# A change to a kernel

A Trainium2 kernel in Tile for eight cores. Each change is traced through the code before it is run; then its result is given, and at the end why.

## The inputs

From the reference program:

~~~python
kernel_name = 'mk_xattn_ffn_d1_seqx_r4_a1f975'
~~~

The reference program's inputs, by name, type and shape, before any split over the cores:

~~~text
x: bfloat16 [4, 512, 512]
ctx_1024: bfloat16 [4, 512, 256]
L0_xattn_Wq: bfloat16 [512, 512]
L0_xattn_bq: bfloat16 [512]
L0_xattn_Wk: bfloat16 [256, 512]
L0_xattn_bk: bfloat16 [512]
L0_xattn_Wv: bfloat16 [256, 512]
L0_xattn_bv: bfloat16 [512]
L0_xattn_Wkv_dca: bfloat16 [256, 1024]
L0_xattn_bkv_dca: bfloat16 [1024]
L0_xattn_qn_w: bfloat16 [32]
L0_xattn_qn_b: bfloat16 [32]
L0_xattn_kn_w: bfloat16 [32]
L0_xattn_kn_b: bfloat16 [32]
L0_xattn_kn_dca_w: bfloat16 [32]
L0_xattn_kn_dca_b: bfloat16 [32]
L0_xattn_Wo: bfloat16 [512, 512]
L0_xattn_bo: bfloat16 [512]
L0_ffn_gate_w: bfloat16 [64, 512]
L0_ffn_w_gate: bfloat16 [64, 352, 512]
L0_ffn_w_up: bfloat16 [64, 352, 512]
L0_ffn_w_down: bfloat16 [64, 512, 352]
L0_ffn_sh_gate: bfloat16 [704, 512]
L0_ffn_sh_up: bfloat16 [704, 512]
L0_ffn_sh_down: bfloat16 [512, 704]
~~~

## The kernel

This version passes the check below. Parts that the changes do not touch are left out, as marked.

~~~python
from contextlib import ExitStack
import concourse.bass as bass
from concourse import mybir
from concourse.masks import make_identity
BF = mybir.dt.bfloat16
F32 = mybir.dt.float32
I32 = mybir.dt.int32
ALU = mybir.AluOpType
ACTF = mybir.ActivationFunctionType
AX = mybir.AxisListType
RG = [list(range(8))]
CORES = ("core_a", "core_b", "hbm")
D, H, HD, NK, NDCA = 512, 16, 32, 496, 16
NE, F, CAP, FS = 8, 352, 384, 704
NT = 16
FT = [0, 128, F - 128]
# ... lines 17 to 26 left out
def kernel(tc, ins, outs):
    nc = tc.nc
    out = outs[0]
    V, S, G, PE = nc.vector, nc.scalar, nc.gpsimd, nc.tensor
    A = {k.replace("L0_xattn_", "").replace("L0_ffn_", ""): v for k, v in ins.items()}
    ydram = nc.dram_tensor("ydram", [2048 + CAP, D], BF, kind="Internal")
    xall = nc.dram_tensor("xall", [2048, D], BF, kind="Internal")
    with ExitStack() as es:
        cst = es.enter_context(tc.sbuf_pool(name="cst", bufs=1))
        wts = es.enter_context(tc.sbuf_pool(name="wts", bufs=1))
        ptr = es.enter_context(tc.psum_pool(name="ptr", bufs=2))
        S.preload_act_table_set("natural_log_exp_and_others")
        pid = V.partition_id()
        p1 = es.enter_context(ExitStack())
        at = p1.enter_context(tc.sbuf_pool(name="at", bufs=1))
        tmp = p1.enter_context(tc.sbuf_pool(name="tmp", bufs=2))
        brow = at.tile([1, 3072], BF, name="brow")
        def load_bias(eng, nm, o, n):
            eng.dma_start(out=brow[:, o:o + n], in_=A[nm][:].unsqueeze(0))
        cT = at.tile([128, 2, 512], BF, name="cT")
        nc.sync.dma_start_transpose(out=cT[:], in_=A["ctx_1024"][0, :, :])
        wkT = at.tile([128, 8, 256], BF, name="wkT")
        nc.sync.dma_start_transpose(out=wkT[:, 0:4, :], in_=A["Wk"][:, :])
        nc.sync.dma_start_transpose(out=wkT[:, 4:8, :], in_=A["Wv"][:, :])
        xb = at.tile([128, 2, D], BF, name="xb")
        nc.scalar.dma_start(out=xb[:], in_=A["x"][0, :, :].rearrange("(a p) d -> p a d", p=128))
        load_bias(nc.scalar, "bk", 512, 512)
        load_bias(nc.scalar, "bv", 1024, 512)
        wqT = at.tile([128, 4, 512], BF, name="wqT")
        nc.sync.dma_start_transpose(out=wqT[:], in_=A["Wq"][:, :])
        load_bias(nc.scalar, "bq", 0, 512)
        load_bias(nc.scalar, "bkv_dca", 1536, 1024)
        wkv = at.tile([128, 2, 2, D], BF, name="wkv")
        nc.sync.dma_start(out=wkv[:, :, 0, :], in_=A["Wk"][:, :].rearrange("(a p) d -> p a d", p=128))
        nc.sync.dma_start(out=wkv[:, :, 1, :], in_=A["Wv"][:, :].rearrange("(a p) d -> p a d", p=128))
        aff0 = at.tile([6, 32], BF, name="aff0")
        for i, nm in enumerate(("qn_w", "qn_b", "kn_w", "kn_b", "kn_dca_w", "kn_dca_b")):
            nc.gpsimd.dma_start(out=aff0[i:i + 1, :], in_=A[nm][:].unsqueeze(0))
        wdkT = at.tile([128, 4, 256], BF, name="wdkT")
        nc.sync.dma_start_transpose(out=wdkT[:], in_=A["Wkv_dca"][:, 0:512])
        wdc = at.tile([128, 2, 1024], BF, name="wdc")
        nc.sync.dma_start(out=wdc[:, :, 512:1024], in_=A["Wkv_dca"][:, 512:1024].rearrange("(a p) d -> p a d", p=128))
        ident = cst.tile([128, 128], BF, name="ident")
        make_identity(nc, ident[:])
        cmat = at.tile([128, 128], BF, name="cmat")
        G.memset(cmat[:], 0.0)
        for r in range(4):
            G.memset(cmat[32 * r:32 * r + 32, 32 * r:32 * r + 32], -1.0 / HD)
        G.affine_select(out=cmat[:], in_=cmat[:], compare_op=ALU.not_equal, fill=1.0 - 1.0 / HD, base=0, pattern=[[-1, 128]], channel_multiplier=1)
        selk = at.tile([128, 64], BF, name="selk")
        G.memset(selk[:], 0.0)
        G.tensor_copy(selk[0:32, 0:32], cmat[0:32, 0:32])
        G.tensor_copy(selk[64:96, 32:64], cmat[64:96, 64:96])
        ones = cst.tile([128, 128], BF, name="ones")
        V.memset(ones[:], 1.0)
        epsc = cst.tile([128, 2], F32, name="epsc")
        V.memset(epsc[:, 0:1], 1e-5)
        V.memset(epsc[:, 1:2], 1e-6)
        hmn = at.tile([128, 128], BF, name="hmn")
        V.memset(hmn[:], 0.0)
        for r in range(4):
            V.memset(hmn[32 * r:32 * r + 32, 32 * r:32 * r + 32], 1.0 / HD)
        qm = at.tile([128, 4, 4, 256], BF, name="qm")
        V.memset(qm[:], 0.0)
        selj = cst.tile([16, 8, 16], BF, name="selj")
        G.memset(selj[:], 1.0)
        G.affine_select(out=selj[:], in_=selj[:], compare_op=ALU.is_equal, fill=0.0, base=0, pattern=[[0, 8], [1, 16]], channel_multiplier=-1)
        bmask = cst.tile([128, 8, 32], BF, name="bmask")
        G.memset(bmask[:], 1.0)
        G.affine_select(out=bmask[:], in_=bmask[:], compare_op=ALU.is_ge, fill=0.0, base=0, pattern=[[-16, 8], [0, 32]], channel_multiplier=1)
        G.affine_select(out=bmask[:], in_=bmask[:], compare_op=ALU.is_ge, fill=0.0, base=15, pattern=[[16, 8], [0, 32]], channel_multiplier=-1)
        wgT = wts.tile([128, 4, NE * F], BF, name="wgT")
        wuT = wts.tile([128, 4, NE * F], BF, name="wuT")
        wdT = wts.tile([128, 3, NE, D], BF, name="wdT")
        shT = wts.tile([128, 2, 4, FS], BF, name="shT")
        sdT = wts.tile([128, 6, D], BF, name="sdT")
        def load_weights():
            for i, nm in enumerate(("sh_gate", "sh_up")):
                nc.sync.dma_start_transpose(out=shT[:, i, :, :], in_=A[nm][:, :])
            nc.sync.dma_start_transpose(out=sdT[:, 0:5, :], in_=A["sh_down"][:, 0:640])
            nc.sync.dma_start_transpose(out=sdT[:, 5:6, :], in_=A["sh_down"][:, FS - 128:FS])
            for h in range(2):
                for nm, dst in (("w_gate", wgT), ("w_up", wuT)):
                    n = NE * F // 2
                    src = A[nm][:, :, :].flatten_outer_dims()
                    nc.sync.dma_start_transpose(out=dst[:, :, h * n:(h + 1) * n], in_=src[h * n:(h + 1) * n, :])
                src = A["w_down"][:, :, :].flatten_outer_dims()[h * 2048:(h + 1) * 2048, :]
                dv = wdT[:].rearrange("p m e d -> p m (e d)")[:, :, h * 2048:(h + 1) * 2048]
                nc.sync.dma_start_transpose(out=dv[:, 0:2, :], in_=src[:, 0:256])
                nc.sync.dma_start_transpose(out=dv[:, 2:3, :], in_=src[:, F - 128:F])
            G.memset(wdT[0:32, 2, :, :], 0.0)
            G.memset(sdT[0:64, 5, :], 0.0)
        wo = at.tile([128, 4, D], BF, name="wo")
        nc.sync.dma_start(out=wo[:], in_=A["Wo"][:, :].rearrange("(a p) d -> p a d", p=128))
        load_bias(nc.sync, "bo", 2560, 512)
        gT = at.tile([128, 4, 64], BF, name="gT")
        nc.sync.dma_start_transpose(out=gT[:], in_=A["gate_w"][:, :])
        load_weights()
        zero = cst.tile([128, 1, D], BF, name="zero")
        G.memset(zero[:], 0.0)
        def row_norm(dst, src, eps, f32dst=None):
            st = tmp.tile([128, 2, 6], F32, name="st")
            mv = tmp.tile([128, 2, 2], F32, name="mv")
            for a in range(2):
                V.bn_stats(st[:, a, :], src[:, a, :])
                V.bn_aggr(mv[:, a, :], st[:, a, :])
            rs = tmp.tile([128, 2], F32, name="rs")
            ve = tmp.tile([128, 2], F32, name="ve")
            S.activation(ve[:], mv[:, :, 1], ACTF.Ln, bias=epsc[:, 0:1])
            S.activation(rs[:], ve[:], ACTF.Exp, scale=-0.5)
            for a in range(2):
                V.tensor_scalar(dst[:, a, :], src[:, a, :], mv[:, a, 0:1], rs[:, a:a + 1], ALU.subtract, ALU.mult)
        def transpose_rows(dst, src, k0=0):
            ps = ptr.tile([128, 4, 256], BF, name="tr")
            for a in range(2):
# ... lines 142 to 341 stand in the diff
        iot = cst.tile([128, 128], BF, name="iot")
        G.iota(iot[:], pattern=[[1, 128]], base=0, channel_multiplier=0, allow_small_or_imprecise_dtypes=True)
        pcol = cst.tile([128, 1], F32, name="pcol")
        G.iota(pcol[:], pattern=[[0, 1]], base=0, channel_multiplier=1, allow_small_or_imprecise_dtypes=True)
        tcon = cst.tile([128, NT, NE, 3], BF, name="tcon")
        G.iota(tcon[:].rearrange("p t e j -> p t (e j)"), pattern=[[1, NT], [0, NE * 3]], base=1, channel_multiplier=0, allow_small_or_imprecise_dtypes=True)
        jcon = cst.tile([128, 1, 3], F32, name="jcon")
        G.iota(jcon[:, 0, :], pattern=[[1, 3]], base=0, channel_multiplier=0, allow_small_or_imprecise_dtypes=True)
        dumo = cst.tile([128, 3], F32, name="dumo")
# ... lines 351 to 369 stand in the diff
            ps = pb.tile([128, 4, 256], F32, name="big")
            for kt in range(4):
                PE.matmul(ps[:, kt, :], kT[:, h // 4, kt * 128:(kt + 1) * 128], qm[:, h // 4, h % 4, :], start=True, stop=True)
            ptl = tmp.tile([128, 4, 256], BF, name="ptl")
            S.activation(ptl[:], ps[:], ACTF.Exp)
            next(side, None)
            if prev is not None:
                if prev[1] % 8 == 0:
                    po = [pb.tile([128, 8, HD + 1], F32, name="sm") for _ in range(2)]
                pv_head(po, *prev)
                if prev[1] % 8 == 7:
                    finish(po, prev[1] // 8)
            prev = (ptl, h)
        for _ in side:
            pass
        px = []
        for a in range(2):
            p_ = ptr.tile([128, 512], F32, name="tr")
# ... lines 388 to 395 stand in the diff
            with tc.For_i(0, H) as h:
                qh = qf[:, bass.ds(h, 1), :].rearrange("p o t -> p (o t)")
                kb = kT[:, bass.ds(h // 4, 1), :].rearrange("p o t -> p (o t)")
                nm = tmp.tile([128, 2], BF, name="mx")
                ps = pb.tile([128, 2, 512], F32, name="big")
                for a in range(2):
                    PE.matmul(ps[:, a, 0:NK], qh[:, a * 128:(a + 1) * 128], kb[:, 0:NK], start=True, stop=True)
                V.tensor_reduce(nm[:], ps[:, :, 0:NK], AX.X, ALU.max, negate=True)
                pst = pb.tile([1, 256], BF, name="big")
                for a in range(2):
                    PE.transpose(pst[:, a * 128:(a + 1) * 128], nm[:, a:a + 1], ident[:])
                nmT = tmp.tile([1, 256], BF, name="nmT")
                V.tensor_copy(nmT[:], pst[:])
                ps = pb.tile([128, 4, 256], F32, name="big")
                for kt in range(4):
                    PE.matmul(ps[:, kt, :], kb[:, kt * 128:(kt + 1) * 128], qh, start=True, stop=False)
                    PE.matmul(ps[:, kt, :], ones[0:1, :], nmT[:], start=False, stop=True)
                ptl = tmp.tile([128, 4, 256], BF, name="ptl")
                S.activation(ptl[:], ps[:], ACTF.Exp)
                pn = pb.tile([128, 2, HD + 1], F32, name="sm")
                for a in range(2):
                    for kt in range(4):
                        np_ = 128 if kt < 3 else NK - 384
                        PE.matmul(pn[:, a, :], ptl[:np_, kt, a * 128:(a + 1) * 128], vsb[:np_, kt, bass.ds(h, 1), :].rearrange("p o t -> p (o t)"), start=(kt == 0), stop=(kt == 3))
                rz = tmp.tile([128, 2], F32, name="rz2")
                V.reciprocal(rz[:], pn[:, :, HD])
                for a in range(2):
                    V.scalar_tensor_tensor(ctx[:, a, bass.ds(h * HD, HD)], pn[:, a, 0:HD], rz[:, a:a + 1], cxd[:, a, bass.ds(h * HD, HD)], ALU.mult, ALU.add)
        order = es.enter_context(ExitStack())
        order.enter_context(tc.manual_schedule(engines={mybir.EngineType.PE, mybir.EngineType.DVE, mybir.EngineType.Activation}))
        cxT = at.tile([128, 4, 256], BF, name="xaT")
        x1 = wts.tile([128, 2, D], F32, name="x1")
        xn = at.tile([128, 2, D], F32, name="wdc")
        xh = wts.tile([128, 2, D], BF, name="xh")
        xl = at.tile([128, 2, D], BF, name="xl")
        xhT = wts.tile([128, 4, 256], BF, name="xhT")
        xlT = at.tile([128, 4, 256], BF, name="xa")
        w2 = wts.tile([128, 2, 64], BF, name="w2")
        st = tmp.tile([128, 2, 6], F32, name="st")
        mv = tmp.tile([128, 2, 2], F32, name="mv")
        rs = tmp.tile([128, 2], F32, name="rs")
        nb = tmp.tile([128, 2], F32, name="nb")
        pts = []
        for a in range(2):
            pst = pb.tile([128, 4, 128], BF, name="big")
            for k in range(4):
                PE.transpose(pst[:, k, :], ctx[:, a, k * 128:(k + 1) * 128], ident[:])
            pts.append(pst)
        V.tensor_copy(cxT[:, :, 0:128], pts[0][:])
        S.copy(cxT[:, :, 128:256], pts[1][:])
        for a in range(2):
            aa = slice(a * 128, (a + 1) * 128)
            for k in range(4):
                PE.matmul(px[a][:], cxT[:, k, aa], wo[:, k, :], start=False, stop=(k == 3), skip_group_check=True)
        for a in range(2):
            V.bn_stats(st[:, a, :], px[a][:])
            V.bn_aggr(mv[:, a, :], st[:, a, :])
            S.activation(rs[:, a:a + 1], mv[:, a, 1:2], ACTF.Ln, bias=epsc[:, 0:1])
            S.activation(rs[:, a:a + 1], rs[:, a:a + 1], ACTF.Exp, scale=-0.5)
        for a in range(2):
            V.scalar_tensor_tensor(nb[:, a:a + 1], mv[:, a, 0:1], -1.0, rs[:, a:a + 1], ALU.mult, ALU.mult)
            V.tensor_scalar(xh[:, a, :], px[a][:], mv[:, a, 0:1], rs[:, a:a + 1], ALU.subtract, ALU.mult)
            S.activation(xn[:, a, :], px[a][:], ACTF.Identity, bias=nb[:, a:a + 1], scale=rs[:, a:a + 1])
        wall = wts.tile([128, 8, 2, 64], BF, name="wall")
        with tc.collective(replica_groups=RG, shared_outs=[xall[:], wall[:]], sems=2) as cc:
            rx, rw = cc.sems
            cc.remote_dma_broadcast_einops(xall[:].rearrange("(r a p) d -> r p a d", p=128, a=2), xh[:], remote_sem=rx, repeat="R p a d -> S R p a d")
            pl = pb.tile([128, 2, 64], F32, name="sm")
            for a in range(2):
                V.tensor_tensor(xl[:, a, :], xn[:, a, :], xh[:, a, :], ALU.subtract)
            pts = []
            for a in range(2):
                pst = pb.tile([128, 2, 4, 128], BF, name="big")
                for i, src in enumerate((xh, xl)):
                    for k in range(4):
                        PE.transpose(pst[:, i, k, :], src[:, a, k * 128:(k + 1) * 128], ident[:])
                pts.append(pst)
            for a in range(2):
                aa = slice(a * 128, (a + 1) * 128)
                V.tensor_copy(xhT[:, :, aa], pts[a][:, 0])
                S.copy(xlT[:, :, aa], pts[a][:, 1])
            for a in range(2):
                aa = slice(a * 128, (a + 1) * 128)
                for i, t in enumerate((xhT, xlT)):
# ... lines 480 to 482 left out
            for f in range(2):
                pg = pb.tile([128, 2, 512], F32, name="big")
# ... lines 485 to 488 left out
            m8 = tmp.tile([128, 2, 8], F32, name="m8")
            nmx = tmp.tile([128, 2], F32, name="nmx")
            e = tmp.tile([128, 2, 64], F32, name="e")
            zz = tmp.tile([128, 2], F32, name="zz")
            em = tmp.tile([128, 2, 64], F32, name="em")
            s6 = tmp.tile([128, 2], F32, name="s6")
            for a in range(2):
                V.max(m8[:, a, :], pl[:, a, :])
                V.tensor_scalar_mul(nmx[:, a:a + 1], m8[:, a, 0:1], -1.0)
                S.activation(e[:, a, :], pl[:, a, :], ACTF.Exp, bias=nmx[:, a:a + 1], accum_out=zz[:, a:a + 1])
            V.tensor_scalar_max(e[:], e[:], 1e-30)
            for a in range(2):
                V.scalar_tensor_tensor(em[:, a, :], pl[:, a, :], m8[:, a, 5:6], e[:, a, :], ALU.is_ge, ALU.mult, accum_out=s6[:, a:a + 1])
            dn = tmp.tile([128, 2], F32, name="dn")
            V.scalar_tensor_tensor(dn[:], zz[:], 1e-20, s6[:], ALU.mult, ALU.add)
            rn = tmp.tile([128, 2], F32, name="rn")
            V.reciprocal(rn[:], dn[:])
            V.tensor_tensor(w2[:], em[:], rn[:].unsqueeze(2).to_broadcast([128, 2, 64]), ALU.mult)
            cc.remote_dma_broadcast_einops(wall[:], w2[:], remote_sem=rw, repeat="R p a f -> S p R a f")
            for a in range(2):
                S.copy(x1[:, a, :], px[a][:])
            for f in range(2):
                sg = wts.tile([128, 256], BF, name=f"esg{f}")
                S.activation(sg[:], early[f][:, 0, :256], ACTF.Silu)
# ... lines 513 to 519 left out
        V.tensor_scalar(mk[:], wc[:], 0.0, None, ALU.is_gt)
        zer2 = wts.tile([128, 1, D], BF, name="zer2")
        V.memset(zer2[:], 0.0)
        nc.sync.dma_start(out=ydram[:].rearrange("(a p) d -> p a d", p=128), in_=zer2[:].to_broadcast([128, 19, D]))
        for f in range(2):
            V.tensor_tensor(hs[:, f, :], early[f][0][:, :256], early[f][1][:], ALU.mult)
        p1.close()
        ls = es.enter_context(tc.sbuf_pool(name="ls", bufs=1, reuse_waits="tile"))
        lt = es.enter_context(tc.sbuf_pool(name="lt", bufs=2, reuse_waits="tile"))
        lg_ = es.enter_context(tc.sbuf_pool(name="lg_", bufs=4, reuse_waits="tile"))
        pgu = es.enter_context(tc.psum_pool(name="pgu", bufs=1, reuse_waits="tile"))
# ... lines 531 to 540 left out
        for i in range(2):
            V.memset(gts[i][:, 256:], 0.0)
            V.memset(uts[i][:, 256:], 0.0)
            G.memset(hts[i][:], 0.0)
# ... lines 545 to 548 left out
        base = ls.tile([128, 2, D], F32, name="base")
        smul = {}
        def shared_gate_up(f):
# ... lines 552 to 558 left out
            S.activation(sg[:, :256], pg[:, :256], ACTF.Silu)
            smul[f] = (pu, sg)
        def shared_mul(f):
            pu, sg = smul[f]
            V.tensor_tensor(hs[:, f, :], pu[:, :256], sg[:, :256], ALU.mult)
        def shared_down(a):
# ... lines 565 to 567 left out
            V.tensor_tensor(base[:, a, :], po_[:], x1[:, a, :], ALU.add)
# ... lines 569 to 571 left out
        def one_hot(e, mm=True):
            if e not in ohd:
                oh = lt.tile([128, NT, 64, 2], BF, name="oh")
                V.tensor_tensor(oh[:], iot[:].rearrange("p (s b) -> p s b", b=2).unsqueeze(1).to_broadcast([128, NT, 64, 2]),
                                pmd[:, :, e, :].unsqueeze(2).to_broadcast([128, NT, 64, 2]), ALU.is_equal)
# ... lines 577 to 603 left out
        pp = ptr.tile([128, NT, NE], F32, name="tr")
# ... lines 605 to 642 left out
        pc = ptr.tile([1, NE], F32, name="tr")
# ... lines 644 to 660 left out
            ps = ptr.tile([128, 4, 256], BF, name="tr")
# ... lines 662 to 665 left out
            ps = ptr.tile([128, 4, 128], BF, name="tr")
# ... lines 667 to 677 left out
        def gate_up(e, m):
# ... lines 679 to 681 left out
            c0 = e * F + FT[m]
# ... lines 683 to 737 left out
        for i in range(14):
            pw = ptr.tile([128, 512], F32, name="tr")
# ... lines 740 to 747 left out
        with tc.collective(replica_groups=RG, shared_outs=[y8[:], fall[:]], sems=8) as cc:
            sem = cc.sems
            for i, (a, c) in enumerate(pieces):
                cc.remote_dma_broadcast_einops(y8[:, a, :, c], yv[a][:, :, c], remote_sem=sem[i], rearrange="R S p d -> S p R d")
            for i, (a, c) in enumerate(pieces):
# ... lines 753 to 757 left out
                cc.remote_dma_broadcast_einops(fall[:, a, :, c], fin[:, a, c], remote_sem=sem[4 + i], repeat="R p d -> S p R d")
# ... lines 759 to 763 left out
~~~

## The check

Each version is built for the chip and then run in the instruction-level simulator with its race detector on. The run must end, and the outputs must be finite and agree with the reference within bounds. A version can fail by a data race, a semaphore race, a deadlock, NaN or inf, wrong values, a read of memory that it has not written, or a refusal by the build. The simulator fills memory that was never written with NaN and refuses most reads of bytes that still belong to an earlier tile. Tile gives a tile its slot at its first write; tiles of one tag take their slots in the order in which the code first writes them, while other ready work may be reordered; a deadlock over slots is found when the kernel is built.

## Change 1, to the kernel above

~~~diff
--- before.py
+++ after.py
@@ -142,200 +142,6 @@
                 for k in range(4):
                     PE.transpose(ps[:, k, a * 128:(a + 1) * 128], src[:, a, k * 128:(k + 1) * 128], ident[:])
             V.tensor_copy(dst[:], ps[:])
-        pk_ctx = es.enter_context(ExitStack())
-        pk = pk_ctx.enter_context(tc.psum_pool(name="pk", bufs=3))
-        def evac(i, dst, src):
-            if i % 2:
-                V.tensor_copy(dst, src)
-            else:
-                S.copy(dst, src)
-        wkv5 = wkv[:].rearrange("p a f (h t d) -> p a (f h) t d", t=2, d=HD)
-        bkv5 = brow[:, 512:1536].rearrange("o (h t d) -> o h t d", t=2, d=HD)
-        wkc = at.tile([128, 2, H, HD], BF, name="wkc")
-        for k in range(2):
-            ps = pk.tile([128, 512], F32, name="pr")
-            for i in range(8):
-                PE.matmul(ps[:, i * 64:(i + 1) * 64], wkT[:, i, k * 128:(k + 1) * 128], selk[:], start=True, stop=True)
-            evac(k, wkc[:, k, :, :].rearrange("p h d -> p (h d)"), ps[:])
-        bcol = at.tile([128, 12], BF, name="bcol")
-        def bias_cols(c0, rows):
-            ps = ptr.tile([128, 4], F32, name="tr")
-            for i, r in enumerate(rows):
-                PE.matmul(ps[:, i:i + 1], r, ones[0:1, 0:1], start=True, stop=True)
-            V.tensor_copy(bcol[:, c0:c0 + 4], ps[:])
-        bkk = at.tile([1, H, HD], BF, name="bkk")
-        V.tensor_copy(bkk[:], bkv5[:, :, 0, :])
-        bias_cols(0, [bkk[:, 4 * b:4 * b + 4, :] for b in range(4)])
-        xa = at.tile([128, 2, D], BF, name="xa")
-        row_norm(xa, xb, 1e-5)
-        xaT = at.tile([128, 4, 256], BF, name="xaT")
-        transpose_rows(xaT, xa)
-        wqc = at.tile([128, 4, D], BF, name="wq")
-        for k in range(4):
-            ps = pk.tile([128, 512], F32, name="pr" if k % 2 else "va")
-            for b in range(4):
-                PE.matmul(ps[:, b * 128:(b + 1) * 128], wqT[:, b, k * 128:(k + 1) * 128], cmat[:], start=True, stop=True)
-            evac(k, wqc[:, k, :], ps[:])
-        bias_cols(4, [brow[:, b * 128:(b + 1) * 128] for b in range(4)])
-        aff4 = at.tile([6, 4, 32], BF, name="aff4")
-        V.tensor_copy(aff4[:], aff0[:].unsqueeze(1).to_broadcast([6, 4, 32]))
-        psa = ptr.tile([128, 6], BF, name="tr")
-        PE.transpose(psa[:], aff4[:].rearrange("p a b -> p (a b)"), ident[:6, :6])
-        aff = at.tile([128, 6], F32, name="aff")
-        V.tensor_copy(aff[:], psa[:])
-        sc = float(HD) ** -0.5
-        V.tensor_scalar_mul(aff[:, 0:2], aff[:, 0:2], sc)
-        vsb = at.tile([128, 4, H, HD + 1], BF, name="vsb")
-        G.memset(vsb[:, :, :, HD:HD + 1], 1.0)
-        kT = at.tile([128, 4, 512], BF, name="kT")
-        G.memset(kT[:, :, NK:512], 0.0)
-        def head_norm(dst, ps, pv, n, ac):
-            sq = tmp.tile([128, 512], BF, name="hsq")
-            S.square(sq[:, :n], ps)
-            PE.matmul(pv, hmn[:], sq[:, :n], start=True, stop=True)
-            rs = tmp.tile([128, 512], F32, name="hrs")
-            S.activation(rs[:, :n], pv, ACTF.Ln, bias=epsc[:, 1:2])
-            S.activation(rs[:, :n], rs[:, :n], ACTF.Exp, scale=-0.5)
-            kn = tmp.tile([128, 512], BF, name="hkn")
-            V.scalar_tensor_tensor(kn[:, :n], ps, aff[:, ac:ac + 1], rs[:, :n], ALU.mult, ALU.mult)
-            return kn
-        qT = at.tile([128, 4, 256], BF, name="qT")
-        def k_block(b):
-            ps = pk.tile([128, 512], F32, name="pr")
-            pv = pk.tile([128, 512], F32, name="va")
-            for k in range(2):
-                PE.matmul(ps[:], wkc[:, k, 4 * b:4 * b + 4, :], cT[:, k, :], start=(k == 0), stop=False)
-            PE.matmul(ps[:], cmat[:], bcol[:, b:b + 1].to_broadcast([128, 512]), start=False, stop=True)
-            kn = head_norm(None, ps[:], pv[:], 512, 2)
-            V.tensor_scalar(kT[:, b, 0:NK], kn[:, 0:NK], aff[:, 3:4], None, ALU.add)
-        def q_block(b2):
-            ps = pk.tile([128, 512], F32, name="pr")
-            pv = pk.tile([128, 512], F32, name="va")
-            for j in range(2):
-                b = b2 * 2 + j
-                o = ps[:, j * 256:(j + 1) * 256]
-                for k in range(4):
-                    PE.matmul(o, wqc[:, k, b * 128:(b + 1) * 128], xaT[:, k, :], start=(k == 0), stop=False)
-                PE.matmul(o, cmat[:], bcol[:, 4 + b:5 + b].to_broadcast([128, 256]), start=False, stop=True)
-            qn = head_norm(None, ps[:], pv[:], 512, 0)
-            for r in range(4):
-                rr = slice(32 * r, 32 * r + 32)
-                V.tensor_scalar(qm[rr, 2 * b2:2 * b2 + 2, r, :], qn[rr, :].rearrange("p (b t) -> p b t", b=2), aff[rr, 1:2], None, ALU.add)
-            G.tensor_scalar(qT[:, 2 * b2:2 * b2 + 2, :], qn[:].rearrange("p (b t) -> p b t", b=2), aff[:, 1:2], None, ALU.add)
-        for i in (0, 4, 1, 2, 5, 3):
-            k_block(i) if i < 4 else q_block(i - 4)
-        for kt in range(4):
-            np_ = 128 if kt < 3 else NK - 384
-            ps = pk.tile([128, 512], F32, name="pr")
-            for k in range(2):
-                PE.matmul(ps[:np_, :], cT[:, k, kt * 128:kt * 128 + np_], wkv5[:, k, :, 1, :], start=(k == 0), stop=False)
-            PE.matmul(ps[:np_, :], ones[0:1, :np_], bkv5[:, :, 1, :], start=False, stop=True)
-            if kt % 2:
-                V.tensor_copy(vsb[:np_, kt, :, 0:HD], ps[:np_, :].rearrange("p (h d) -> p h d", d=HD))
-            else:
-                S.copy(vsb[:np_, kt, :, 0:HD], ps[:np_, :].rearrange("p (h d) -> p h d", d=HD))
-        pk_ctx.close()
-        pb = p1.enter_context(tc.psum_pool(name="pb", bufs=2, reuse_waits="tile"))
-        flag = at.tile([1, 1], I32, name="flag")
-        cxd = at.tile([128, 2, 512], F32, name="cxd")
-        def side_work():
-            for k in range(2):
-                psw = ptr.tile([128, 512], F32, name="tr")
-                for b in range(4):
-                    PE.matmul(psw[:, b * 128:(b + 1) * 128], wdkT[:, b, k * 128:(k + 1) * 128], cmat[:], start=True, stop=True)
-                V.tensor_copy(wdc[:, k, 0:512], psw[:])
-            wdcc = wdc
-            bias_cols(8, [brow[:, 1536 + b * 128:1536 + (b + 1) * 128] for b in range(4)])
-            yield
-            psd = ptr.tile([128, 2, 64], F32, name="tr")
-            for b in range(4):
-                for k in range(2):
-                    PE.matmul(psd[:, 0, b * 16:(b + 1) * 16], wdcc[:, k, b * 128:(b + 1) * 128], cT[:, k, NK:512], start=(k == 0), stop=False)
-                PE.matmul(psd[:, 0, b * 16:(b + 1) * 16], cmat[:], bcol[:, 8 + b:9 + b].to_broadcast([128, 16]), start=False, stop=True)
-            psv0 = ptr.tile([16, 512], F32, name="tr")
-            for k in range(2):
-                PE.matmul(psv0[:], cT[:, k, NK:512], wdc[:, k, 512:1024], start=(k == 0), stop=False)
-            PE.matmul(psv0[:], ones[0:1, :16], brow[:, 2048:2560], start=False, stop=True)
-            vd = at.tile([16, 512], BF, name="vd")
-            V.tensor_copy(vd[:], psv0[:])
-            sqd = tmp.tile([128, 64], BF, name="sqd")
-            S.square(sqd[:], psd[:, 0, :64])
-            yield
-            PE.matmul(psd[:, 1, :64], hmn[:], sqd[:], start=True, stop=True)
-            rsd = tmp.tile([128, 64], F32, name="rsd")
-            S.activation(rsd[:], psd[:, 1, :64], ACTF.Ln, bias=epsc[:, 1:2])
-            S.activation(rsd[:], rsd[:], ACTF.Exp, scale=-0.5)
-            kdn = tmp.tile([128, 64], BF, name="kdn")
-            V.scalar_tensor_tensor(kdn[:], psd[:, 0, :64], aff[:, 4:5], rsd[:], ALU.mult, ALU.mult)
-            bdk = at.tile([128, 4, 4, 16], BF, name="bdk")
-            G.memset(bdk[:], 0.0)
-            for r in range(4):
-                V.tensor_scalar(bdk[32 * r:32 * r + 32, :, r, :], kdn[32 * r:32 * r + 32, :64].rearrange("p (b j) -> p b j", j=16), aff[32 * r:32 * r + 32, 5:6], None, ALU.add)
-            bdv = at.tile([128, 2, 8, HD], BF, name="bdv")
-            psv = ptr.tile([128, 2, 256], F32, name="tr")
-            for hf in range(2):
-                PE.matmul(psv[:, hf, :], selj[:].rearrange("j h k -> j (h k)"), vd[:, hf * 256:(hf + 1) * 256], start=True, stop=True)
-            for hf in range(2):
-                V.tensor_tensor(bdv[:, hf, :, :], psv[:, hf, :].rearrange("p (h d) -> p h d", d=HD), bmask[:], ALU.mult)
-            yield
-            pss = ptr.tile([128, 2, 256], F32, name="tr")
-            for a in range(2):
-                for b in range(4):
-                    for r in range(4):
-                        PE.matmul(pss[:, a, b * 64 + r * 16:b * 64 + (r + 1) * 16], qm[:, b, r, a * 128:(a + 1) * 128], bdk[:, b, r, :], start=True, stop=True)
-            sd3 = pss[:].rearrange("p a (h j) -> p (a h) j", j=16)
-            yield
-            md = tmp.tile([128, 32], F32, name="md")
-            V.reduce_max(md[:], sd3, AX.X)
-            sd = tmp.tile([128, 32, 16], F32, name="hrs")
-            V.tensor_tensor(sd[:], sd3, md[:].unsqueeze(2).to_broadcast([128, 32, 16]), ALU.subtract)
-            ed = tmp.tile([128, 32, 16], F32, name="hrs")
-            S.activation(ed[:], sd[:], ACTF.Exp)
-            zd = tmp.tile([128, 32], F32, name="zd")
-            V.reduce_sum(zd[:], ed[:], AX.X)
-            rd = tmp.tile([128, 32], F32, name="rd")
-            V.reciprocal(rd[:], zd[:])
-            pd = tmp.tile([128, 32, 16], BF, name="hkn")
-            V.tensor_tensor(pd[:], ed[:], rd[:].unsqueeze(2).to_broadcast([128, 32, 16]), ALU.mult)
-            yield
-            pst = ptr.tile([128, 4, 128], BF, name="tr")
-            pdT = at.tile([128, 4, 128], BF, name="pdT")
-            for g in range(4):
-                PE.transpose(pst[:, g, :], pd[:, g * 8:(g + 1) * 8, :], ident[:])
-            V.tensor_copy(pdT[:], pst[:])
-            yield
-            for a in range(2):
-                psx = ptr.tile([128, 512], F32, name="tr")
-                for hf in range(2):
-                    PE.matmul(psx[:, hf * 256:(hf + 1) * 256], pdT[:, a * 2 + hf, :], bdv[:, hf, :, :], start=True, stop=True)
-                V.tensor_copy(cxd[:, a, :], psx[:])
-            yield
-            sqk = at.tile([128, 4, 512], BF, name="wq")
-            sqq = at.tile([128, 4, 256], BF, name="xl")
-            G.tensor_tensor(sqq[:], qT[:], qT[:], ALU.mult)
-            G.tensor_tensor(sqk[:], kT[:], kT[:], ALU.mult)
-            yield
-            pn = ptr.tile([128, 96], F32, name="tr")
-            hs4 = hmn[:].rearrange("p (r d) -> p r d", d=HD)[:, :, 0]
-            for b in range(4):
-                for a in range(2):
-                    PE.matmul(pn[:, (a * 4 + b) * 4:(a * 4 + b) * 4 + 4], sqq[:, b, a * 128:(a + 1) * 128], hs4, start=True, stop=True)
-                for kt in range(4):
-                    PE.matmul(pn[:, 32 + (kt * 4 + b) * 4:36 + (kt * 4 + b) * 4], sqk[:, b, kt * 128:(kt + 1) * 128], hs4, start=True, stop=True)
-            yield
-            mx = tmp.tile([128, 2], BF, name="mx")
-            V.reduce_max(mx[:, 0:1], pn[:, 0:32], AX.X)
-            V.reduce_max(mx[:, 1:2], pn[:, 32:96], AX.X)
-            yield
-            pmx = ptr.tile([1, 2, 128], BF, name="tr")
-            for i in range(2):
-                PE.transpose(pmx[:, i, :], mx[:, i:i + 1], ident[:])
-            yield
-            m2 = tmp.tile([1, 2], F32, name="m2")
-            V.reduce_max(m2[:], pmx[:], AX.X)
-            V.tensor_scalar(flag[:], m2[:, 0:1], m2[:, 1:2], 70.0 * 70.0 / 1024.0, ALU.mult, ALU.is_gt)
-            yield
-        side = side_work()
         utri = cst.tile([128, 128], BF, name="utri")
         G.memset(utri[:], 1.0)
         G.affine_select(out=utri[:], in_=utri[:], compare_op=ALU.is_gt, fill=0.0, base=0, pattern=[[1, 128]], channel_multiplier=-1)
@@ -351,19 +157,257 @@
         G.iota(dumo[:], pattern=[[128, 3]], base=DUMMY + 128, channel_multiplier=1, allow_small_or_imprecise_dtypes=True)
         pidt = cst.tile([1, 1], BF, name="pidt")
         V.tensor_copy(pidt[:], iot[0:1, bass.ds(pid * 8, 1)])
+        pk_ctx = es.enter_context(ExitStack())
+        pk = pk_ctx.enter_context(tc.psum_pool(name="pk", bufs=3))
+        order1 = es.enter_context(ExitStack())
+        order1.enter_context(tc.manual_schedule(engines={mybir.EngineType.PE, mybir.EngineType.DVE, mybir.EngineType.Activation}))
+        for i in range(12):
+            pw = ptr.tile([128, 512], F32, name="tr")
+            PE.matmul(pw[:], ones[:], ones[:].unsqueeze(1).to_broadcast([128, 4, 128]), start=True, stop=True)
+        wkv5 = wkv[:].rearrange("p a f (h t d) -> p a (f h) t d", t=2, d=HD)
+        bkv5 = brow[:, 512:1536].rearrange("o (h t d) -> o h t d", t=2, d=HD)
+        wkc = at.tile([128, 2, H, HD], BF, name="wkc")
+        wqc = at.tile([128, 4, D], BF, name="wq")
+        bcol = at.tile([128, 12], BF, name="bcol")
+        def evac(i, dst, src):
+            if i % 2:
+                V.tensor_copy(dst, src)
+            else:
+                S.copy(dst, src)
+        def bias_cols(c0, rows):
+            ps = ptr.tile([128, 4], F32, name="tr")
+            for i, r in enumerate(rows):
+                PE.matmul(ps[:, i:i + 1], r, ones[0:1, 0:1], start=True, stop=True)
+            return ps
+        bkk = at.tile([1, H, HD], BF, name="bkk")
+        V.tensor_copy(bkk[:], bkv5[:, :, 0, :])
+        aff4 = at.tile([6, 4, 32], BF, name="aff4")
+        V.tensor_copy(aff4[:], aff0[:].unsqueeze(1).to_broadcast([6, 4, 32]))
+        pbk = bias_cols(0, [bkk[:, 4 * b:4 * b + 4, :] for b in range(4)])
+        xa = at.tile([128, 2, D], BF, name="xa")
+        xst = tmp.tile([128, 2, 6], F32, name="st")
+        xmv = tmp.tile([128, 2, 2], F32, name="mv")
+        for a in range(2):
+            V.bn_stats(xst[:, a, :], xb[:, a, :])
+            V.bn_aggr(xmv[:, a, :], xst[:, a, :])
+        xve = tmp.tile([128, 2], F32, name="ve")
+        xrs = tmp.tile([128, 2], F32, name="rs")
+        S.activation(xve[:], xmv[:, :, 1], ACTF.Ln, bias=epsc[:, 0:1])
+        S.activation(xrs[:], xve[:], ACTF.Exp, scale=-0.5)
+        V.tensor_copy(bcol[:, 0:4], pbk[:])
+        psa = ptr.tile([128, 6], BF, name="tr")
+        PE.transpose(psa[:], aff4[:].rearrange("p a b -> p (a b)"), ident[:6, :6])
+        aff = at.tile([128, 6], F32, name="aff")
+        V.tensor_copy(aff[:], psa[:])
+        sc = float(HD) ** -0.5
+        V.tensor_scalar_mul(aff[:, 0:2], aff[:, 0:2], sc)
+        for k in range(2):
+            ps = pk.tile([128, 512], F32, name="pr")
+            for i in range(8):
+                PE.matmul(ps[:, i * 64:(i + 1) * 64], wkT[:, i, k * 128:(k + 1) * 128], selk[:], start=True, stop=True)
+            evac(k, wkc[:, k, :, :].rearrange("p h d -> p (h d)"), ps[:])
+        for a in range(2):
+            V.tensor_scalar(xa[:, a, :], xb[:, a, :], xmv[:, a, 0:1], xrs[:, a:a + 1], ALU.subtract, ALU.mult)
+        vsb = at.tile([128, 4, H, HD + 1], BF, name="vsb")
+        G.memset(vsb[:, :, :, HD:HD + 1], 1.0)
+        kT = at.tile([128, 4, 512], BF, name="kT")
+        G.memset(kT[:, :, NK:512], 0.0)
+        xaT = at.tile([128, 4, 256], BF, name="xaT")
+        blk = {}
+        def blk_a(i, pool, names):
+            ps = pool.tile([128, 512], F32, name=names[0])
+            if i < 4:
+                for k in range(2):
+                    PE.matmul(ps[:], wkc[:, k, 4 * i:4 * i + 4, :], cT[:, k, :], start=(k == 0), stop=False)
+                PE.matmul(ps[:], cmat[:], bcol[:, i:i + 1].to_broadcast([128, 512]), start=False, stop=True)
+            else:
+                for j in range(2):
+                    b = (i - 4) * 2 + j
+                    o = ps[:, j * 256:(j + 1) * 256]
+                    for k in range(4):
+                        PE.matmul(o, wqc[:, k, b * 128:(b + 1) * 128], xaT[:, k, :], start=(k == 0), stop=False)
+                    PE.matmul(o, cmat[:], bcol[:, 4 + b:5 + b].to_broadcast([128, 256]), start=False, stop=True)
+            sq = tmp.tile([128, 512], BF, name="hsq")
+            S.square(sq[:], ps[:])
+            blk[i] = (ps, sq)
+        def blk_b(i, pool, names):
+            ps, sq = blk[i]
+            pv = pool.tile([128, 512], F32, name=names[1])
+            PE.matmul(pv[:], hmn[:], sq[:], start=True, stop=True)
+            rs = tmp.tile([128, 512], F32, name="hrs")
+            S.activation(rs[:], pv[:], ACTF.Ln, bias=epsc[:, 1:2])
+            S.activation(rs[:], rs[:], ACTF.Exp, scale=-0.5)
+            blk[i] = (ps, rs)
+        def blk_c(i):
+            ps, rs = blk[i]
+            ac = 2 if i < 4 else 0
+            kn = tmp.tile([128, 512], BF, name="hkn")
+            V.scalar_tensor_tensor(kn[:], ps[:], aff[:, ac:ac + 1], rs[:], ALU.mult, ALU.mult)
+            if i < 4:
+                V.tensor_scalar(kT[:, i, 0:NK], kn[:, 0:NK], aff[:, 3:4], None, ALU.add)
+            else:
+                b2 = i - 4
+                for r in range(4):
+                    rr = slice(32 * r, 32 * r + 32)
+                    V.tensor_scalar(qm[rr, 2 * b2:2 * b2 + 2, r, :], kn[rr, :].rearrange("p (b t) -> p b t", b=2), aff[rr, 1:2], None, ALU.add)
+        def v_block(kt):
+            np_ = 128 if kt < 3 else NK - 384
+            ps = pk.tile([128, 512], F32, name="pr")
+            for k in range(2):
+                PE.matmul(ps[:np_, :], cT[:, k, kt * 128:kt * 128 + np_], wkv5[:, k, :, 1, :], start=(k == 0), stop=False)
+            PE.matmul(ps[:np_, :], ones[0:1, :np_], bkv5[:, :, 1, :], start=False, stop=True)
+            evac(kt, vsb[:np_, kt, :, 0:HD], ps[:np_, :].rearrange("p (h d) -> p h d", d=HD))
+        PRVA = ("pr", "va")
+        blk_a(0, pk, PRVA)
+        psx = ptr.tile([128, 4, 256], BF, name="tr")
+        for a in range(2):
+            for k in range(4):
+                PE.transpose(psx[:, k, a * 128:(a + 1) * 128], xa[:, a, k * 128:(k + 1) * 128], ident[:])
+        V.tensor_copy(xaT[:], psx[:])
+        pbk = bias_cols(4, [brow[:, b * 128:(b + 1) * 128] for b in range(4)])
+        for k in range(4):
+            ps = pk.tile([128, 512], F32, name="pr" if k % 2 else "va")
+            for b in range(4):
+                PE.matmul(ps[:, b * 128:(b + 1) * 128], wqT[:, b, k * 128:(k + 1) * 128], cmat[:], start=True, stop=True)
+            evac(k, wqc[:, k, :], ps[:])
+            if k == 0:
+                V.tensor_copy(bcol[:, 4:8], pbk[:])
+        blk_b(0, pk, PRVA)
+        blk_a(4, pk, PRVA)
+        blk_c(0)
+        blk_a(1, pk, PRVA)
+        blk_b(4, pk, PRVA)
+        blk_c(4)
+        v_block(0)
+        blk_b(1, pk, PRVA)
+        v_block(1)
+        blk_c(1)
+        v_block(2)
+        v_block(3)
+        pk_ctx.close()
+        pb = p1.enter_context(tc.psum_pool(name="pb", bufs=2, reuse_waits="tile"))
+        flag = at.tile([1, 1], I32, name="flag")
+        cxd = at.tile([128, 2, 512], F32, name="cxd")
+        def side_work():
+            TR = ("tr", "tr")
+            for i in (2, 5, 3):
+                blk_a(i, ptr, TR)
+                yield
+                blk_b(i, ptr, TR)
+                blk_c(i)
+                yield
+            for k in range(2):
+                psw = ptr.tile([128, 512], F32, name="tr")
+                for b in range(4):
+                    PE.matmul(psw[:, b * 128:(b + 1) * 128], wdkT[:, b, k * 128:(k + 1) * 128], cmat[:], start=True, stop=True)
+                V.tensor_copy(wdc[:, k, 0:512], psw[:])
+            pbk = bias_cols(8, [brow[:, 1536 + b * 128:1536 + (b + 1) * 128] for b in range(4)])
+            V.tensor_copy(bcol[:, 8:12], pbk[:])
+            sqk = at.tile([128, 4, 512], BF, name="wq")
+            sqq = at.tile([128, 4, 256], BF, name="xl")
+            for r in range(4):
+                rr = slice(32 * r, 32 * r + 32)
+                G.tensor_tensor(sqq[rr], qm[rr, :, r, :], qm[rr, :, r, :], ALU.mult)
+            yield
+            psd = ptr.tile([128, 2, 64], F32, name="tr")
+            for b in range(4):
+                for k in range(2):
+                    PE.matmul(psd[:, 0, b * 16:(b + 1) * 16], wdc[:, k, b * 128:(b + 1) * 128], cT[:, k, NK:512], start=(k == 0), stop=False)
+                PE.matmul(psd[:, 0, b * 16:(b + 1) * 16], cmat[:], bcol[:, 8 + b:9 + b].to_broadcast([128, 16]), start=False, stop=True)
+            psv0 = ptr.tile([16, 512], F32, name="tr")
+            for k in range(2):
+                PE.matmul(psv0[:], cT[:, k, NK:512], wdc[:, k, 512:1024], start=(k == 0), stop=False)
+            PE.matmul(psv0[:], ones[0:1, :16], brow[:, 2048:2560], start=False, stop=True)
+            sqd = tmp.tile([128, 64], BF, name="sqd")
+            S.square(sqd[:], psd[:, 0, :])
+            vd = at.tile([16, 512], BF, name="vd")
+            V.tensor_copy(vd[:], psv0[:])
+            V.tensor_tensor(sqk[:, 0:2, :], kT[:, 0:2, :], kT[:, 0:2, :], ALU.mult)
+            yield
+            PE.matmul(psd[:, 1, :], hmn[:], sqd[:], start=True, stop=True)
+            rsd = tmp.tile([128, 64], F32, name="rsd")
+            S.activation(rsd[:], psd[:, 1, :], ACTF.Ln, bias=epsc[:, 1:2])
+            S.activation(rsd[:], rsd[:], ACTF.Exp, scale=-0.5)
+            kdn = tmp.tile([128, 64], BF, name="kdn")
+            V.scalar_tensor_tensor(kdn[:], psd[:, 0, :], aff[:, 4:5], rsd[:], ALU.mult, ALU.mult)
+            bdk = at.tile([128, 4, 4, 16], BF, name="bdk")
+            G.memset(bdk[:], 0.0)
+            for r in range(4):
+                V.tensor_scalar(bdk[32 * r:32 * r + 32, :, r, :], kdn[32 * r:32 * r + 32, :64].rearrange("p (b j) -> p b j", j=16), aff[32 * r:32 * r + 32, 5:6], None, ALU.add)
+            yield
+            bdv = at.tile([128, 2, 8, HD], BF, name="bdv")
+            psv = ptr.tile([128, 2, 256], F32, name="tr")
+            for hf in range(2):
+                PE.matmul(psv[:, hf, :], selj[:].rearrange("j h k -> j (h k)"), vd[:, hf * 256:(hf + 1) * 256], start=True, stop=True)
+            pss = ptr.tile([128, 2, 256], F32, name="tr")
+            for a in range(2):
+                for b in range(4):
+                    for r in range(4):
+                        PE.matmul(pss[:, a, b * 64 + r * 16:b * 64 + (r + 1) * 16], qm[:, b, r, a * 128:(a + 1) * 128], bdk[:, b, r, :], start=True, stop=True)
+            sd3 = pss[:].rearrange("p a (h j) -> p (a h) j", j=16)
+            for hf in range(2):
+                V.tensor_tensor(bdv[:, hf, :, :], psv[:, hf, :].rearrange("p (h d) -> p h d", d=HD), bmask[:], ALU.mult)
+            md = tmp.tile([128, 32], F32, name="md")
+            V.reduce_max(md[:], sd3, AX.X)
+            sd = tmp.tile([128, 32, 16], F32, name="hrs")
+            V.tensor_tensor(sd[:], sd3, md[:].unsqueeze(2).to_broadcast([128, 32, 16]), ALU.subtract)
+            yield
+            ed = tmp.tile([128, 32, 16], F32, name="hrs")
+            S.activation(ed[:], sd[:], ACTF.Exp)
+            zd = tmp.tile([128, 32], F32, name="zd")
+            V.reduce_sum(zd[:], ed[:], AX.X)
+            rd = tmp.tile([128, 32], F32, name="rd")
+            V.reciprocal(rd[:], zd[:])
+            pd = tmp.tile([128, 32, 16], BF, name="hkn")
+            V.tensor_tensor(pd[:], ed[:], rd[:].unsqueeze(2).to_broadcast([128, 32, 16]), ALU.mult)
+            V.tensor_tensor(sqk[:, 2:4, :], kT[:, 2:4, :], kT[:, 2:4, :], ALU.mult)
+            yield
+            yield
+            pn = ptr.tile([128, 96], F32, name="tr")
+            hs4 = hmn[:].rearrange("p (r d) -> p r d", d=HD)[:, :, 0]
+            for b in range(4):
+                for a in range(2):
+                    PE.matmul(pn[:, (a * 4 + b) * 4:(a * 4 + b) * 4 + 4], sqq[:, b, a * 128:(a + 1) * 128], hs4, start=True, stop=True)
+                for kt in range(4):
+                    PE.matmul(pn[:, 32 + (kt * 4 + b) * 4:36 + (kt * 4 + b) * 4], sqk[:, b, kt * 128:(kt + 1) * 128], hs4, start=True, stop=True)
+            pst = ptr.tile([128, 4, 128], BF, name="tr")
+            pdT = at.tile([128, 4, 128], BF, name="pdT")
+            for g in range(4):
+                PE.transpose(pst[:, g, :], pd[:, g * 8:(g + 1) * 8, :], ident[:])
+            mx = tmp.tile([128, 2], BF, name="mx")
+            V.reduce_max(mx[:, 0:1], pn[:, 0:32], AX.X)
+            V.reduce_max(mx[:, 1:2], pn[:, 32:96], AX.X)
+            V.tensor_copy(pdT[:], pst[:])
+            yield
+            pmx = ptr.tile([1, 2, 128], BF, name="tr")
+            for i in range(2):
+                PE.transpose(pmx[:, i, :], mx[:, i:i + 1], ident[:])
+            m2 = tmp.tile([1, 2], F32, name="m2")
+            V.reduce_max(m2[:], pmx[:], AX.X)
+            V.tensor_scalar(flag[:], m2[:, 0:1], m2[:, 1:2], 70.0 * 70.0 / 1024.0, ALU.mult, ALU.is_gt)
+            yield
+            for a in range(2):
+                psx = ptr.tile([128, 512], F32, name="tr")
+                for hf in range(2):
+                    PE.matmul(psx[:, hf * 256:(hf + 1) * 256], pdT[:, a * 2 + hf, :], bdv[:, hf, :, :], start=True, stop=True)
+                V.tensor_copy(cxd[:, a, :], psx[:])
+            yield
+        side = side_work()
         ctx = at.tile([128, 2, D], BF, name="wkc")
         def pv_head(po, ptl, h):
             for a in range(2):
                 for kt in range(4):
                     np_ = 128 if kt < 3 else NK - 384
                     PE.matmul(po[a][:, h % 8, :], ptl[:np_, kt, a * 128:(a + 1) * 128], vsb[:np_, kt, h, :], start=(kt == 0), stop=(kt == 3))
+        cmh = at.tile([128, 2, 2, 8, HD], F32, name="cmh")
         def finish(po, hh):
             for a in range(2):
                 rz = tmp.tile([128, 8], F32, name="rz")
                 V.reciprocal(rz[:], po[a][:, :, HD])
-                cm = tmp.tile([128, 8, HD], F32, name="cm")
-                V.tensor_tensor(cm[:], po[a][:, :, 0:HD], rz[:].unsqueeze(2).to_broadcast([128, 8, HD]), ALU.mult)
-                V.tensor_tensor(ctx[:, a, hh * 256:(hh + 1) * 256], cm[:].rearrange("p h d -> p (h d)"), cxd[:, a, hh * 256:(hh + 1) * 256], ALU.add)
+                V.tensor_tensor(cmh[:, hh, a], po[a][:, :, 0:HD], rz[:].unsqueeze(2).to_broadcast([128, 8, HD]), ALU.mult)
+        def add_dca(hh):
+            for a in range(2):
+                V.tensor_tensor(ctx[:, a, hh * 256:(hh + 1) * 256], cmh[:, hh, a].rearrange("p h d -> p (h d)"), cxd[:, a, hh * 256:(hh + 1) * 256], ALU.add)
         prev = None
         po = None
         for h in range(H):
@@ -388,8 +432,11 @@
             PE.matmul(p_[:], ident[:], xb[:, a, :], start=True, stop=False, skip_group_check=True)
             PE.matmul(p_[:], ones[0:1, :], brow[:, 2560:3072], start=False, stop=False, skip_group_check=True)
             px.append(p_)
+        add_dca(0)
         pv_head(po, *prev)
         finish(po, 1)
+        add_dca(1)
+        order1.close()
         unsafe = nc.values_load(flag[0:1, 0:1], min_val=0, max_val=1)
         with tc.If(unsafe != 0):
             qf = qm[:].rearrange("p b r t -> p (b r) t")
~~~

### Trace

1. The hunks, in order.
 - Hunk 1 removes the projection phase, the head norms and the old `side_work`. `utri`, `iot`, `pcol`, `tcon`, `jcon`, `dumo`, `pidt` now come ahead of that work.
 - Hunk 2 reinstates it inside `order1`, a `manual_schedule` over PE, DVE and Activation. It adds 12 `pw` matmuls on tag `tr`, splits blocks into `blk_a/blk_b/blk_c`, defers blocks 2, 5, 3 into the side generator on `ptr`, drops `qT`, adds `cmh`, and splits `finish` from `add_dca`.
 - Hunk 3 adds `add_dca(0)`, `add_dca(1)` and `order1.close()` before `values_load`.

2. Space. `cmh` is 2*2*8*32*4 = 4096 bytes per partition. Gone are `qT` (4*256*2 = 2048) and the two `cm` buffers of `tmp` (2*1024 = 2048). The net is zero; `xst`, `xmv`, `xve`, `xrs` reuse the tags `st`, `mv`, `ve`, `rs`. PSUM: `ptr` 2 banks plus `pr` 3 and `va` 3 makes 8. After `pk_ctx.close()`, `big` takes 2 banks twice, `sm` 2 and `tr` 2, again 8. The Trainium skill's PSUM page gives 8 banks of 2 KiB, so both phases fit exactly.

3. Warm-up. `PE.matmul(pw[:], ones[:], ones[:].unsqueeze(1).to_broadcast([128, 4, 128]), ...)` streams 512 bf16 columns into 512 fp32, one bank. `ones` is written by `V.memset(ones[:], 1.0)` far above. The tiles have no reader, so each is released by its own writer. Two slots serve twelve tiles with no wait on another engine.

4. With three engines in program order, can a slot wait form a cycle in the `pk` phase? Tag `pr`, supposing slots rotate: wkc0 s0, wkc1 s1, block 0 s2, wqc k=1 s0, wqc k=3 s1, block 4 s2. Block 4 then waits for block 0's last reader, the `scalar_tensor_tensor` in `blk_c(0)`, which is written after `blk_a(4, pk, PRVA)`. That looks dangerous. The reader is on DVE, though. It needs `rs`, from ACT's Ln and Exp in `blk_b(0)`, which needs the `pv` matmul of `blk_b(0)`. That matmul precedes `blk_a(4)` on PE, and the ACT pair precedes block 4's square. DVE's earlier work there (evac 1 and 3, `bcol[:, 4:8]`) needs only earlier PE work. PE stalls, and no cycle forms. With any free slot taken instead, wqc1's would serve.

5. Rest of `pr`: block 1 s0 (wqc1 evacuated), v0 s1, v1 s2 (after `blk_c(4)`, earlier in text), v2 s0 (after `blk_c(1)`, earlier), v3 s1 (v0's `S.copy`). Tag `va`: wqc0, wqc2, pv0, pv4, pv1; pv4 reuses wqc0's slot and pv1 wqc2's, both evacuated by then.

6. Tag `tr` in this phase: pw..., pbk, psa, psx, pbk. psx needs the first pbk freed by `V.tensor_copy(bcol[:, 0:4], pbk[:])`. On DVE this sits after the bn statistics and before `evac(1)`. It needs PE only up to pbk. The second pbk needs psa freed by the `aff` copy, also earlier. ACT's first items, Ln and Exp of `xve`, need only `xmv`. No engine waits on a later item.

7. Are deferred blocks written before their readers? One `next(side, None)` runs per h. h=0: `blk_a(2)`; h=1: b and c of 2; h=2, 3: block 5; h=4, 5: block 3. The main matmul at h reads `kT[:, h // 4]` and `qm[:, h // 4, h % 4]`. At h=0..3 these are blocks 0 of both, at h=4..7 kT block 1 and qm 1; `blk_c(0)`, `blk_c(1)` and `blk_c(4)` precede the loop. At h=8 kT block 2 (done at h=1) and qm 2 (done at h=3); at h=12 kT block 3 (done at h=5). Each write stands earlier in the trace, so the reads find it.

8. Side steps after that: h=6 wdc, bcol and sqq; h=7 psd; h=8 bdk; h=9 sd; h=10 pd; h=11 empty; h=12 mx and pdT; h=13 flag; h=14 cxd. The generator ends at h=15, and `for _ in side` finds nothing. `cxd` and `flag` both exist before `add_dca(0)` and `values_load`.

9. Tag `tr` in the side work, two live at most: ps and pv of a block, freed by `blk_c` and Ln; psw twice then pbk; psd with psv0; psv with pss, psv first written after `kdn` has read psd; pn with pst; pmx after the `mx` reductions; psx twice; then the two `px`. Each reader that frees a slot precedes the next first write in text. The skill's rule that a `first_mm` clears bits over a bank, not data, matters for psd: its row 1 matmul starts after row 0's groups are complete, so only finished sums lose their bits.

10. Single-buffer tags. `ctx` shares `wkc`; its first write is now in `add_dca(0)`, and wkc's last reader is `blk_a(3)` at h=4. `sqk` shares `wq`; first write at h=7, wqc last read by `blk_a(5)` at h=2. `sqq` on `xl` is read by pn, before the later `xl`. `cxT` on `xaT` follows `blk_a(5)`. All are in order.

11. Main loop under program order. `ptl` h needs the slot of h-2, read by `pv_head` in iteration h-1. `sm`: the second `po` pair comes at h=9, and `finish(po, 0)` at h=8 has read the first. `finish` no longer needs `cxd`, which would not yet exist at h=8; `cmh` carries the value until `add_dca`. `cmh[:, hh, a]` is [128, 8, 32], matching `po[a][:, :, 0:HD]`.

12. Does replacing `qT` change values? `qm[rr, :, r, :]` holds, on partitions 32r..32r+31, the same normalised query plus bias. `sqq[rr]` is [32, 4, 256], the square of it; four bands cover 128 partitions, with both inputs in one quadrant. GpSimd reads only SBUF here. `sqk` on DVE is split 0:2 and 2:4, both before pn at h=12; kT's columns 496 to 511 are zeroed by `G.memset`. In the printed lines the unsafe branch reads `qm`, not `qT`.

13. Remaining operands. `xa` uses the same statistics and epsilon as the old `row_norm`. `bias_cols` now returns its tile and each of three callers copies it: `bcol[:, 0:4]`, `[:, 4:8]`, `[:, 8:12]`. DVE sums in `add_dca` start at partition 0. No DVE instruction gets two PSUM tensors: `finish` takes one plus SBUF `rz`, and `blk_c` takes ps plus SBUF `rs`.

14. `order1.close()` comes before `tc.If`, so the branch is outside the ordered region as before. `pk_ctx` closes inside `order1`, while pk is the newest PSUM pool. How the builder treats a pool closing there is not shown in code; the later `p1.close()` inside `order` has the same shape.

15. Weighing: no fault was met. The riskiest access is block 4's `pr` slot against block 0, closed by `blk_b(0, pk, PRVA)` standing before `blk_a(4, pk, PRVA)`. The deferred `kT` and `qm` blocks come next, closed by the counts in step 7. The forecast is a pass, with slot deadlock under forced order as the residual risk.

Verdict before the run: it passes the check (chance of passing: 83 in 100).

### Result

The version passed the check.

## Why change 1 passed

A near version read memory that it had not written, or went out of bounds:

~~~text
concourse.bass_interp.WorkerFailure: Worker process crashed during simulation: 1 (exit code 1), 2 (exit code 1), 3 (exit code 1), 4 (exit code 1), 5 (exit code 1), 6 (exit code 1), 7 (exit code 1), 8 (exit code 1)
Worker 1 raised RuntimeError: Attempt to read data for sbuf tensor cxd_421 (id: 63) accessed memory that's uninitialized
(The other workers' errors are in this exception's `raised`, and on stderr.)
~~~

From that version to this one:

~~~diff
--- before.py
+++ after.py
@@ -400,11 +400,13 @@
                     np_ = 128 if kt < 3 else NK - 384
                     PE.matmul(po[a][:, h % 8, :], ptl[:np_, kt, a * 128:(a + 1) * 128], vsb[:np_, kt, h, :], start=(kt == 0), stop=(kt == 3))
+        cmh = at.tile([128, 2, 2, 8, HD], F32, name="cmh")
         def finish(po, hh):
             for a in range(2):
                 rz = tmp.tile([128, 8], F32, name="rz")
                 V.reciprocal(rz[:], po[a][:, :, HD])
-                cm = tmp.tile([128, 8, HD], F32, name="cm")
-                V.tensor_tensor(cm[:], po[a][:, :, 0:HD], rz[:].unsqueeze(2).to_broadcast([128, 8, HD]), ALU.mult)
-                V.tensor_tensor(ctx[:, a, hh * 256:(hh + 1) * 256], cm[:].rearrange("p h d -> p (h d)"), cxd[:, a, hh * 256:(hh + 1) * 256], ALU.add)
+                V.tensor_tensor(cmh[:, hh, a], po[a][:, :, 0:HD], rz[:].unsqueeze(2).to_broadcast([128, 8, HD]), ALU.mult)
+        def add_dca(hh):
+            for a in range(2):
+                V.tensor_tensor(ctx[:, a, hh * 256:(hh + 1) * 256], cmh[:, hh, a].rearrange("p h d -> p (h d)"), cxd[:, a, hh * 256:(hh + 1) * 256], ALU.add)
         prev = None
         po = None
@@ -431,6 +433,8 @@
             PE.matmul(p_[:], ones[0:1, :], brow[:, 2560:3072], start=False, stop=False, skip_group_check=True)
             px.append(p_)
+        add_dca(0)
         pv_head(po, *prev)
         finish(po, 1)
+        add_dca(1)
         order1.close()
         unsafe = nc.values_load(flag[0:1, 0:1], min_val=0, max_val=1)
~~~

`cxd` is the place where this could most easily break. The change puts six steps for blocks 2, 5 and 3 at the front of `side_work` and moves the `cxd` copies to the end. One `next(side, None)` runs per head, so `V.tensor_copy(cxd[:, a, :], psx[:])` is traced at h=14. `finish(po, 0)` is called at h=8, when `prev[1] % 8 == 7` first holds.

In the old kernel the `cxd` copies came at h=6, before that call, so the same add inside `finish` was safe there.

The near version kept the add in `finish`. Its message names the tensor: `sbuf tensor cxd_421` "accessed memory that's uninitialized". The reader is that add with hh=0: `finish(po, 1)` comes after the loop, and so does the unsafe branch, the only other printed reader of `cxd`.

Here `finish` writes only `rz` and `cmh[:, hh, a]`, and does not read `cxd`. `add_dca(0)`, which reads `cxd`, stands after `for _ in side:` and the `px` matmuls. The deciding rule comes from the code and the message: a read traced ahead of the only write has no producer to wait for. `cmh` has one place per half and per `a`, so half 0 survives until its late add. For half 1, `add_dca(1)` follows `finish(po, 1)`.

The trace in hindsight. The forecast was right. Steps 7, 8 and 11 decide it: `cxd` is filled at h=14, `finish(po, 0)` runs at h=8, and `cmh` holds the half until `add_dca`. The recount agrees: six block steps at h=0 to 5, the bare `yield` at h=11, `flag` at h=13. Step 15 ranks block 4's `pr` slot as riskiest; the near run shows that the sharper edge was `cxd`, which step 11 had closed. 

Step 14 rested on unseen pool handling. The pass settles that closing `pk_ctx` inside `order1` builds, and that the forced order of steps 4 to 6 makes no slot deadlock. It settles nothing about a chip, where this version is not run.

To carry over. When steps are added to or reordered in a generator advanced once per loop trip, recount the trip at which each result is written, and compare it with the trip of every read in the loop body outside the generator.
